# A change to a kernel

A Trainium2 kernel in raw Bass. Each change is traced through the code before it is run; then its result is given, and at the end why.

## The inputs

From the reference program:

~~~python
kernel_name = 'mk_xattn_ffn_d1_seqx_r4_0668e9'
~~~

The reference program's inputs, by name, type and shape:

~~~text
x: float32 [2, 1024, 256]
ctx_768: float32 [2, 77, 192]
L0_xattn_Wq: float32 [256, 512]
L0_xattn_Wk: float32 [192, 512]
L0_xattn_Wv: float32 [192, 512]
L0_xattn_Wo: float32 [512, 256]
L0_xattn_bo: float32 [256]
L0_ffn_w_gate: float32 [1024, 256]
L0_ffn_w_up: float32 [1024, 256]
L0_ffn_w_down: float32 [256, 1024]
~~~

## The kernel

This version passes the check below. Parts that the changes do not touch are left out, as marked.

~~~python
from contextlib import ExitStack
import concourse.bass as bass
from concourse import mybir
F32 = mybir.dt.float32
F32R = mybir.dt.float32r
F16 = mybir.dt.float16
BF16 = mybir.dt.bfloat16
ALU = mybir.AluOpType
ACT = mybir.ActivationFunctionType
AX_X = mybir.AxisListType.X
P = 128
B, S, D = 2, 1024, 256
CTX, DC = 77, 192
H, DH = 8, 64
INNER = H * DH
FF = 1024
PER_BATCH = S // P
TILES = B * PER_BATCH
KD = D // P
KC = 2
PC = DC // KC
HC = INNER // P
ROWS = H * CTX
HALF = ROWS // 2
PT = 5
PAD = PT * P
KF = FF // P
HF = FF // 2
LN_EPS = 1e-5
Q_EPS = 1e-5
SCALE = DH ** -0.5
QMAX = 127.0
F16_ZERO = 1536.0
MAGIC = float(2 ** 23 + 0x6600)
ROUND = float(3 * 2 ** 22)
XG = 4
NG = TILES // XG
WCH = 6
WC = 1024
TAIL = CTX - P // 2
WARM_UP = 7
SLOTS = 4
RING = 8
def build(nc, x, x_t, ctx_t, wq_t, wk, wv, wo, bo, wg_t, wu_t, wd_t, out):
    with ExitStack() as stack:
        def sb(name, shape, dt=F32):
            return stack.enter_context(nc.sbuf_tensor(name, shape, dt))
        def sem(name):
            return stack.enter_context(nc.semaphore(name))
        x_sb = sb("x_sb", [P, TILES, D])
        ctx_sb = sb("ctx_sb", [PC, KC, B * CTX])
        wq_sb = sb("wq_sb", [P, HC, D])
# ... lines 53 to 58 left out
        ident = sb("ident", [P, P])
        ident16 = sb("ident16", [P, P], F16)
        ones = sb("ones", [P, P])
        bias_row = sb("bias_row", [1, 32])
# ... lines 63 to 67 left out
        bw_hi = sb("bw_hi", [P, B, PT, D], F32R)
# ... lines 69 to 102 left out
        x_rounded = sb("x_rounded", [P, 2, D])
        xq_t = sb("xq_t", [P, 2, KD, P], BF16)
        g_relu = sb("g_relu", [P, 2, HF])
        g_sq = sb("g_sq", [P, 2, HF])
        h_sb = sb("h_sb", [P, 2, FF])
        h_least = sb("h_least", [P, TILES])
        h_unit_down = sb("h_unit_down", [P, TILES])
        h_amax = sb("h_amax", [P, 2])
        h_step = sb("h_step", [P, 2])
        h_mul = sb("h_mul", [P, 2])
        y_unit = sb("y_unit", [P, TILES])
        h_rounded = sb("h_rounded", [P, 2, FF])
        h_q = sb("h_q", [P, 2, FF], BF16)
        bank = [stack.enter_context(nc.psum_tensor(f"bank{n}", [P, 512], F32)) for n in range(8)]
        pt_ps = (bank[4][:, 0:3 * P], bank[5][:, 0:2 * P])
        PT_CUT = (slice(0, 3), slice(3, PT))
        ht_ps = bank[5][:, :].bitcast(F16)
        xq_ps = bank[6][:, 0:P].bitcast(F16)
        down_ps = (bank[7][:, 0:D], bank[4][:, 0:D])
        hq_t = w_sb[:, 0:2, :].rearrange("p c n -> p (c n)").bitcast(BF16).rearrange(
            "p (s k q) -> p s k q", s=SLOTS, k=KF)
        x_in = [sem(f"x_in{g}") for g in range(NG)]
        xt_in = [sem(f"xt_in{g}") for g in range(NG)]
        k_in, q_in, v_in, o_in = sem("k_in"), sem("q_in"), sem("v_in"), sem("o_in")
        w_in = [sem(f"w_in{n}") for n in range(3)]
        q_summed, q_meaned, q_centred = sem("q_summed"), sem("q_meaned"), sem("q_centred")
        ident_set, consts_set = sem("ident_set"), sem("consts_set")
        k_done, k_copied = sem("k_done"), sem("k_copied")
        v_done, v_copied, v_zeroed = sem("v_done"), sem("v_copied"), sem("v_zeroed")
        a_done, a_hi_done, a_lo_done = sem("a_done"), sem("a_hi_done"), sem("a_lo_done")
        bw_done, bw_hi_done, bw_lo_done = sem("bw_done"), sem("bw_hi_done"), sem("bw_lo_done")
        stats_done, mv_done, ve_done = sem("stats_done"), sem("mv_done"), sem("ve_done")
        rstd_done = sem("rstd_done")
# ... lines 136 to 150 left out
        xr_done, xqt_done, xqt_copied = sem("xr_done"), sem("xqt_done"), sem("xqt_copied")
        gate_up_done = sem("gate_up_done")
        relu_done, square_done, h_done = sem("relu_done"), sem("square_done"), sem("h_done")
        hamax_done, hstep_done, hmul_done = sem("hamax_done"), sem("hstep_done"), sem("hmul_done")
        yunit_done = sem("yunit_done")
        hr_done, hq_done = sem("hr_done"), sem("hq_done")
        ht_in = [sem(f"ht_in{u}") for u in range(2)]
        ht_done, ht_copied = sem("ht_done"), sem("ht_copied")
        down_done, y_done, stored = sem("down_done"), sem("y_done"), sem("stored")
        block = stack.enter_context(nc.Block())
        x_view = x.rearrange("b (p i) d -> p i b d", p=P)
        out_view = out.rearrange("b (p i) d -> p i b d", p=P)
        IG = XG // B
        def a_place(g):
            c, n = divmod(g, 4)
            first = n % 2 + 4 * (n // 2)
            return c, bank[(0, 1, 2, 3, 6, 7, 0, 1)[g]], slice(first, first + 3, 2)
        AG = 4 * KD
        def v_place(c):
            return bank[4 + c // 2][:, (c % 2) * B * CTX:(c % 2 + 1) * B * CTX]
        def v_blocks(n, e):
            rows = slice(e * DH, (e + 1) * DH)
            v = bank[4 + n][rows, 0:2 * B * CTX].rearrange("p (c b j) -> p c b j", c=2, b=B)
            place = v_diag[rows, :, 2 * n:2 * n + 2, :].rearrange("p b c r -> p c b r")
            return ((place[:, :, :, e * DH:(e + 1) * DH], v[:, :, :, 0:P // 2]),
                    (place[:, :, :, P + e * TAIL:P + (e + 1) * TAIL], v[:, :, :, P // 2:CTX]))
        BW_GROUPS = [(b, kt, min(2, PT - kt), bank[((7, 4, 5), (6, 6, 6))[b][kt // 2]]) for b in range(B) for kt in range(0, PT, 2)]
        BG = len(BW_GROUPS) // B
        def after(t, n):
            return not isinstance(t, int) or t >= n
        def inside(t):
            return not isinstance(t, int) or 0 <= t < TILES
        @block.sync
        def _(sp):
            sp.dma_start(wk_sb[:, :, :], wk.rearrange("(c p) n -> p c n", p=PC)).then_inc(k_in, 16)
            def load_x(g):
                for b in range(B):
                    sp.dma_start(x_sb[:, g * XG + b:(g + 1) * XG:B, :],
                                 x_view[:, g * IG:(g + 1) * IG, b, :]).then_inc(x_in[g], 16)
            def load_xt(g):
                sp.dma_start(xt_sb[:, g * XG:(g + 1) * XG, :, :].rearrange("p t k q -> p (t k q)"),
                             x_t[:, g * XG * D:(g + 1) * XG * D]).then_inc(xt_in[g], 16)
            def load_w(n, w):
                sp.dma_start(w_sb[:, 2 * n:2 * n + 2, :].rearrange("p c n -> p (c n)").rearrange(
                    "p (k m) -> p k m", m=w.shape[1]), w.rearrange("(k p) m -> p k m", p=P)).then_inc(w_in[n], 16)
            sp.dma_start(wq_sb[:, :, :], wq_t.rearrange("(c p) n -> p c n", p=P)).then_inc(q_in, 16)
            sp.dma_start(wv_sb[:, :, :], wv.rearrange("(c p) n -> p c n", p=PC)).then_inc(v_in, 16)
            load_xt(0)
            load_w(0, wg_t)
            load_x(0)
            sp.dma_start(wo_sb[:, :, :], wo.rearrange("(c p) n -> p c n", p=P)).then_inc(o_in, 16)
            sp.dma_start(bo_sb[:, :], bo.rearrange("(a n) -> a n", a=1)).then_inc(o_in, 16)
            load_w(1, wu_t)
            load_xt(1)
            load_x(1)
            load_w(2, wd_t)
            for g in range(2, NG):
                load_xt(g)
                load_x(g)
            def transpose_h(t, n):
                sp.wait_ge(hq_done, t + 1)
                if after(t, SLOTS):
                    sp.wait_ge(down_done, t - SLOTS + 1)
                sp.dma_start_transpose(hq_t[:, n, :, :], h_q[:, n % 2, :]).then_inc(ht_in[n % 2], 16)
            def store(t):
                sp.wait_ge(y_done, t + 1)
                sp.dma_start(out_view[:, t // B, t % B, :], x_sb[:, t, :]).then_inc(stored, 16)
            for t in range(TILES + 2):
                if t < TILES - 1:
                    transpose_h(t, t % SLOTS)
                if t >= 2:
                    store(t - 2)
            sp.wait_ge(stored, 16 * TILES)
        @block.gpsimd
        def _(pool):
            pool.memset(ident[:, :], 0.0).then_inc(ident_set, 1)
            pool.memset(ident16[:, :], 0.0).then_inc(ident_set, 1)
            pool.wait_ge(ident_set, 2)
            for m in (ident, ident16):
                pool.affine_select(out=m[:, :], in_=m[:, :], compare_op=ALU.not_equal, fill=1.0, base=0,
                                   pattern=[[-1, P]], channel_multiplier=1).then_inc(ident_set, 1)
# ... lines 232 to 239 left out
            def invert_std(g):
                tiles = slice(g * XG, (g + 1) * XG)
                pool.wait_ge(ve_done, g + 1)
                pool.tensor_tensor(rstd[:, tiles], var_eps[:, tiles], minus_half[:, tiles],
                                   ALU.pow).then_inc(rstd_done, 1)
            def normalise(t, u):
                pool.wait_ge(inv_done, t + 1)
                if after(t, 2):
                    pool.wait_ge(pt_done, 2 * t - 2)
                pool.tensor_tensor(probs[:, u, 0:HC * P].rearrange("p (h j) -> p h j", h=H),
                                   expd[:, u, :].rearrange("p (h j) -> p h j", h=H)[:, :, 0:P // 2],
                                   inv_sum[:, u, :].unsqueeze(2).to_broadcast([P, H, P // 2]), ALU.mult)
                pool.tensor_tensor(probs[:, u, HC * P:PAD].rearrange("p (c r) -> p c r", r=32)[:, :, 0:2 * TAIL]
                                   .rearrange("p c (e j) -> p c e j", e=2),
                                   expd[:, u, :].rearrange("p (c e j) -> p c e j", c=HC, e=2)[:, :, :, P // 2:CTX],
                                   inv_sum[:, u, :].rearrange("p (c e) -> p c e", e=2).unsqueeze(3)
                                   .to_broadcast([P, HC, 2, TAIL]), ALU.mult).then_inc(probs_done, 1)
            def split_x(t):
                if t >= RING:
                    pool.wait_ge(scores_done, t - RING + 1)
                if t % XG == 0:
                    pool.wait_ge(xt_in[t // XG], 16)
                pool.tensor_copy(xt_hi[:, t % RING, :, :], xt_sb[:, t, :, :]).then_inc(xt_hi_done, 1)
                pool.wait_ge(xt_hi_done, t + 1)
                pool.tensor_tensor(xt_lo[:, t % RING, :, :], xt_sb[:, t, :, :], xt_hi[:, t % RING, :, :].bitcast(F32),
                                   ALU.subtract).then_inc(xt_lo_done, 1)
            def centre(t):
                one = bass.ds(t, 1)
                pool.wait_ge(agg2_done, t + 1)
                pool.tensor_tensor(xc_sb[:, one, :], x_sb[:, one, :],
                                   mv2[:, one, 0:1].to_broadcast([P, 1, D]),
                                   ALU.subtract).then_inc(xc_done, 1)
            def invert_std2(half):
                tiles = slice(half * PER_BATCH, (half + 1) * PER_BATCH)
                pool.wait_ge(ve2_done, half + 1)
                pool.tensor_tensor(rstd2[:, tiles], var_eps2[:, tiles], minus_half[:, tiles],
                                   ALU.pow).then_inc(rstd2_done, 1)
            def round_w(n):
                one = bass.ds(n, 1)
                pool.tensor_scalar(w_sb[:, one, :], w_sb[:, one, :], w_scale[:, one], ROUND, ALU.mult,
                                   ALU.add).then_inc(w_rounded, 1)
            def round_h(t, u):
                pool.wait_ge(hmul_done, t + 1)
                if after(t, 2):
                    pool.wait_ge(hq_done, t - 1)
                pool.sem_inc(pool_waited, 1)
                pool.tensor_scalar(h_rounded[:, u, :], h_sb[:, u, :], h_mul[:, u:u + 1], MAGIC, ALU.mult,
                                   ALU.add).then_inc(hr_done, 1)
            def narrow_h(t, u, pair):
                pool.wait_ge(hr_done, t + 1)
                if after(t, 2):
                    pool.wait_ge(ht_in[u], pair * 16)
                pool.tensor_scalar(h_q[:, u, :], h_rounded[:, u, :], 1.0, -MAGIC, ALU.mult,
                                   ALU.add).then_inc(hq_done, 1)
            def round_x(t, u):
                one = bass.ds(t, 1)
                pool.wait_ge(xqt_done, t - 1)
                pool.tensor_scalar(x_rounded[:, u, :].unsqueeze(1), xc_sb[:, one, :], x_mul[:, one], MAGIC, ALU.mult,
                                   ALU.add).then_inc(xr_done, 1)
            def step(t, u):
                normalise(t, u)
                for ahead in SPLIT_IN[t]:
                    split_x(ahead)
                if after(t, 2):
                    centre(t - 2)
            SPLIT_IN = ((6, 7), (), (8, 9), (10, 11), (12,), (), (), (13,), (), (), (14,), (15,), (), (), (), ())
            for t in range(4):
                split_x(t)
            invert_std(0)
            for t in range(4, 6):
                split_x(t)
            step(0, 0)
            step(1, 1)
            invert_std(1)
            for t in range(2, TILES + 2):
                if t < TILES:
                    step(t, t % 2)
                else:
                    centre(t - 2)
                if t == 4 or t == 8:
# ... lines 320 to 333 left out
                    narrow_h(0, 0, 0)
            invert_std2(1)
            round_x(4, 0)
            round_h(1, 1)
            narrow_h(1, 1, 0)
            round_x(5, 1)
            pool.wait_ge(least_done, 2)
            for t in range(2, TILES):
                round_h(t, t % 2)
                if t < TILES - 1:
                    narrow_h(t, t % 2, t // 2)
                if inside(t + 4):
                    round_x(t + 4, t % 2)
        @block.scalar
        def _(act):
            act.dma_start(ctx_sb[:, :, :], ctx_t.rearrange("(c p) n -> p c n", p=PC)).then_inc(k_in, 16)
            def split_pt(t):
                for n in range(2):
                    act.wait_ge(pt_done, 2 * t + n + 1)
                    act.activation(pt_hi[:, PT_CUT[n], :], pt_ps[n].rearrange("p (k q) -> p k q", q=P),
                                   ACT.Copy).then_inc(pt_hi_done, 1)
            def round_bw(n):
                b, kt, count, ps = BW_GROUPS[n]
                act.wait_ge(bw_done, n + 1)
                act.activation(bw_hi[:, b, kt:kt + count, :].rearrange("p k d -> p (k d)"), ps[:, 0:count * D],
                               ACT.Copy).then_inc(bw_hi_done, 1)
            def exps(t, u):
                act.wait_ge(bias_done, t + 1)
                if after(t, 2):
                    act.wait_ge(probs_done, t - 1)
                for h in range(H):
                    ps = bank[2 * u + h // (H // 2)]
                    col = (h % (H // 2)) * CTX
                    last = act.activation(expd[:, u, h * CTX:(h + 1) * CTX], ps[:, col:col + CTX], ACT.Exp,
                                          bias=exp_bias[:, u, h:h + 1], scale=rstd[:, bass.ds(t, 1)],
                                          accum_out=exp_sum[:, u, h:h + 1])
                last.then_inc(exp_done, 1)
            def sum_w(n):
                act.wait_ge(w_in[n], 16)
                if n:
                    act.wait_ge(w_abs_done, 1)
                act.activation(h_rounded[:, :, :].rearrange("p u f -> p (u f)"), w_sb[:, 2 * n:2 * n + 2, :].rearrange("p c n -> p (c n)"),
                               ACT.Abs, accum_out=w_sum[:, n:n + 1]).then_inc(w_abs_done, 1)
            def step(t, u):
                split_pt(t)
                if inside(t + 2):
                    exps(t + 2, u)
            act.wait_ge(k_done, 1)
            act.activation(kv_t[:, 0:3, :], bank[6][:, 0:3 * B * CTX].rearrange("p (c n) -> p c n", c=3),
                           ACT.Copy).then_inc(k_copied, 1)
            act.activation(kv_t[:, 3, :], bank[7][:, 0:B * CTX], ACT.Copy).then_inc(k_copied, 1)
            act.wait_ge(v_done, 1)
            act.wait_ge(v_zeroed, 1)
            for e in range(2):
                for place, ps in v_blocks(0, e):
                    act.activation(place, ps, ACT.Copy).then_inc(v_copied, 1)
            for g in range(AG):
                c, ps, heads = a_place(g)
                act.wait_ge(a_done, g + 1)
                act.activation(a_hi[:, :, c, :].rearrange("p b (h j) -> p h b j", h=H)[:, heads],
                               ps[:, 0:2 * B * CTX].rearrange("p (h b j) -> p h b j", h=2, b=B),
                               ACT.Copy).then_inc(a_hi_done, 1)
            sum_w(0)
            exps(0, 0)
            exps(1, 1)
            step(0, 0)
            round_bw(BG)
            step(1, 1)
            round_bw(BG + 1)
            round_bw(BG + 2)
            sum_w(2)
            step(2, 0)
            step(3, 1)
            with act.Fori(2, 6) as pair:
                step(2 * pair, 0)
                step(2 * pair + 1, 1)
            def gate_relu(t, f):
                act.wait_ge(gate_up_done, 2 * t + f + 1)
                if after(t, 1):
                    act.wait_ge(square_done, 2 * t + f - 1)
                act.activation(g_relu[:, f, :], bank[2 * f][:, :], ACT.Relu).then_inc(relu_done, 1)
            def gate_square(t, f):
                act.wait_ge(relu_done, 2 * t + f + 1)
                if after(t, 1):
                    act.wait_ge(h_done, 2 * t + f - 1)
                act.activation(g_sq[:, f, :], g_relu[:, f, :], ACT.Square).then_inc(square_done, 1)
            def copy_last_ht():
                act.wait_ge(ht_done, 1)
                act.wait_ge(down_done, TILES - SLOTS)
                act.activation(hq_t[:, SLOTS - 1, :, :].rearrange("p k q -> p (k q)"), ht_ps, ACT.Copy,
                               bias=-F16_ZERO).then_inc(ht_copied, 1)
            def copy_xqt(t, u):
                act.wait_ge(xqt_done, t + 1)
                if after(t, 2):
                    act.wait_ge(gate_up_done, 2 * t - 2)
                act.activation(xq_t[:, u, :, :].rearrange("p k q -> p (k q)"), xq_ps, ACT.Copy,
                               bias=-F16_ZERO).then_inc(xqt_copied, 1)
            def ff_step(t, u):
                if inside(t + 2):
                    gate_relu(t + 2, 0)
                if inside(t + 2):
                    gate_square(t + 2, 0)
                if inside(t + 3):
                    copy_xqt(t + 3, 1 - u)
                if inside(t + 2):
                    gate_relu(t + 2, 1)
                if inside(t + 2):
                    gate_square(t + 2, 1)
            step(TILES - 4, 0)
            copy_xqt(0, 0)
            step(TILES - 3, 1)
            split_pt(TILES - 2)
            gate_relu(0, 0)
            gate_square(0, 0)
            copy_xqt(1, 1)
            gate_relu(0, 1)
            gate_square(0, 1)
            split_pt(TILES - 1)
            for t in range(-1, 2):
                ff_step(t, t % 2)
            with act.Fori(1, PER_BATCH - 2) as pair:
                ff_step(2 * pair, 0)
                ff_step(2 * pair + 1, 1)
            for t in range(TILES - 4, TILES):
                ff_step(t, t % 2)
            copy_last_ht()
        @block.vector
        def _(dve):
            def ln_stats(g):
                for t in range(g * XG, (g + 1) * XG):
                    tile_stats(t)
                gather_stats(g)
            def tile_stats(t):
                if t % XG == 0:
                    dve.wait_ge(x_in[t // XG], 16 * B)
                dve.bn_stats(stats[:, t, :], x_sb[:, t, :]).then_inc(stats_done, 1)
            def gather_stats(g):
                for t in range(g * XG, (g + 1) * XG):
                    dve.wait_ge(stats_done, t + 1)
                    dve.bn_aggr(mv[:, t, :], stats[:, t, :]).then_inc(mv_done, 1)
                dve.wait_ge(mv_done, (g + 1) * XG)
                dve.tensor_scalar(var_eps[:, g * XG:(g + 1) * XG], mv[:, g * XG:(g + 1) * XG, 1], LN_EPS, None,
                                  ALU.add).then_inc(ve_done, 1)
            def centre_q():
                dve.wait_ge(q_in, 16)
                dve.tensor_reduce(wq_sum[:, :], wq_sb[:, :, :], AX_X, ALU.add).then_inc(q_summed, 1)
                dve.wait_ge(q_summed, 1)
                dve.tensor_scalar(wq_mean[:, :], wq_sum[:, :], 1.0 / D, None, ALU.mult).then_inc(q_meaned, 1)
                dve.wait_ge(q_meaned, 1)
                for c in range(HC):
                    dve.tensor_scalar(wq_sb[:, c, :], wq_sb[:, c, :], wq_mean[:, c:c + 1], SCALE, ALU.subtract,
                                      ALU.mult).then_inc(q_centred, 1)
            def score_max(t, u):
                dve.wait_ge(scores_done, t + 1)
                if after(t, 2):
                    dve.wait_ge(exp_done, t - 1)
                for n in range(2):
                    last = dve.tensor_reduce(neg_max[:, u, n * H // 2:(n + 1) * H // 2],
                                             bank[2 * u + n][:, 0:HALF].rearrange("p (h j) -> p h j", j=CTX),
                                             AX_X, ALU.max, negate=True)
                last.then_inc(max_done, 1)
            def scale_max(t, u):
                dve.wait_ge(max_done, t + 1)
                if isinstance(t, int) and t % XG == 0:
                    dve.wait_ge(rstd_done, t // XG + 1)
                dve.tensor_scalar(exp_bias[:, u, :], neg_max[:, u, :], rstd[:, bass.ds(t, 1)], None,
                                  ALU.mult).then_inc(bias_done, 1)
            def invert(t, u):
                dve.wait_ge(exp_done, t + 1)
                dve.reciprocal(inv_sum[:, u, :], exp_sum[:, u, :]).then_inc(inv_done, 1)
            def split_pt(t):
                for n in range(2):
                    dve.wait_ge(pt_hi_done, 2 * t + n + 1)
                    dve.tensor_tensor(pt_lo[:, PT_CUT[n], :], pt_ps[n].rearrange("p (k q) -> p k q", q=P),
                                      pt_hi[:, PT_CUT[n], :].bitcast(F32), ALU.subtract).then_inc(pt_lo_done, 1)
            def split_bw(n):
                b, kt, count, ps = BW_GROUPS[n]
                hi, lo = (m[:, b, kt:kt + count, :].rearrange("p k d -> p (k d)") for m in (bw_hi, bw_lo))
                if n < BG:
                    dve.wait_ge(bw_done, n + 1)
                    dve.tensor_copy(hi, ps[:, 0:count * D]).then_inc(bw_hi_done, 1)
                dve.wait_ge(bw_hi_done, n + 1)
                dve.tensor_tensor(lo, ps[:, 0:count * D], hi.bitcast(F32), ALU.subtract).then_inc(bw_lo_done, 1)
            def residual(t, u):
                one = bass.ds(t, 1)
                dve.wait_ge(attn_done, t + 1)
                dve.tensor_tensor(x_sb[:, one, :], x_sb[:, one, :], bank[7][:, 0:D].unsqueeze(1),
                                  ALU.add).then_inc(x1_done, 1)
            def residual_stats(t, u):
                dve.wait_ge(x1_done, t + 1)
                dve.bn_stats(stats2[:, u, :].unsqueeze(1), x_sb[:, bass.ds(t, 1), :]).then_inc(stats2_done, 1)
            def aggregate(t, u):
                dve.wait_ge(stats2_done, t + 1)
                dve.bn_aggr(mv2[:, bass.ds(t, 1), :].rearrange("p a b -> p (a b)"), stats2[:, u, :]
                            ).then_inc(agg2_done, 1)
            def add_eps(half):
                tiles = slice(half * PER_BATCH, (half + 1) * PER_BATCH)
                dve.wait_ge(agg2_done, (half + 1) * PER_BATCH)
                dve.tensor_scalar(var_eps2[:, tiles], mv2[:, tiles, 1], LN_EPS, None, ALU.add).then_inc(ve2_done, 1)
            def magnitude(t):
                one = bass.ds(t, 1)
                dve.wait_ge(xc_done, t + 1)
                dve.tensor_reduce(x_amax[:, one], xc_sb[:, one, :], AX_X, ALU.max,
                                  apply_absolute_value=True).then_inc(xamax_done, 1)
            def clip_w(n):
                one = bass.ds(n, 1)
                dve.wait_ge(w_rounded, n + 1)
                dve.tensor_scalar(w_q[:, one, :], w_sb[:, one, :], ROUND, 1.0, ALU.subtract,
                                  ALU.min).then_inc(w_clipped, 1)
            def clip_w_below(n):
                one = bass.ds(n, 1)
                dve.wait_ge(w_clipped, n + 1)
                dve.tensor_scalar(w_q[:, one, :], w_q[:, one, :], -1.0, None, ALU.max).then_inc(w_quantised, 1)
            def step(t, u):
                if inside(t + 1):
                    invert(t + 1, 1 - u)
                if after(t, 1):
                    residual(t - 1, 1 - u)
                if t == 1:
                    split_bw(BG + 1)
                split_pt(t)
                if t < 2:
                    split_bw(BG + 2 * t)
                if after(t, 1):
                    residual_stats(t - 1, 1 - u)
                if after(t, 2):
                    magnitude(t - 2)
                if after(t, 1):
                    aggregate(t - 1, 1 - u)
                if inside(t + 3):
                    score_max(t + 3, 1 - u)
                    scale_max(t + 3, 1 - u)
            def quantiser_x(half):
                tiles = slice(half * PER_BATCH, (half + 1) * PER_BATCH)
                base = 8 * half
                dve.wait_ge(xamax_done, (half + 1) * PER_BATCH)
                dve.wait_ge(rstd2_done, half + 1)
                dve.tensor_tensor(x_step[:, tiles], x_amax[:, tiles], rstd2[:, tiles], ALU.mult).then_inc(xcoef, 1)
                dve.wait_ge(xcoef, base + 1)
                dve.tensor_scalar(x_step[:, tiles], x_step[:, tiles], Q_EPS, None, ALU.max).then_inc(xcoef, 1)
                dve.wait_ge(xcoef, base + 2)
                dve.reciprocal(x_inv[:, tiles], x_step[:, tiles]).then_inc(xcoef, 1)
                dve.tensor_tensor(x_step2[:, tiles], x_step[:, tiles], x_step[:, tiles], ALU.mult).then_inc(xcoef, 1)
                dve.wait_ge(xcoef, base + 4)
                dve.scalar_tensor_tensor(x_mul[:, tiles], x_inv[:, tiles], QMAX, rstd2[:, tiles], ALU.mult,
                                         ALU.mult).then_inc(xcoef, 1)
                dve.scalar_tensor_tensor(h_unit[:, tiles], x_step2[:, tiles], w_gain[:, 0:1], x_step[:, tiles],
                                         ALU.mult, ALU.mult).then_inc(xcoef, 1)
                dve.wait_ge(xcoef, base + 6)
                dve.reciprocal(x_inv[:, tiles], h_unit[:, tiles]).then_inc(xcoef, 1)
                dve.tensor_scalar(h_unit_down[:, tiles], h_unit[:, tiles], w_mean[:, 2:3], None,
                                  ALU.mult).then_inc(xcoef, 1)
                dve.wait_ge(xcoef, base + 8)
                dve.tensor_scalar(h_least[:, tiles], x_inv[:, tiles], Q_EPS, None, ALU.mult).then_inc(least_done, 1)
                dve.wait_ge(least_done, half + 1)
# ... lines 589 to 591 left out
            for e in range(2):
                for place, ps in v_blocks(1, e):
                    dve.tensor_copy(place, ps).then_inc(v_copied, 1)
            for g in range(AG):
                c, ps, heads = a_place(g)
                hi, lo = (m[:, :, c, :].rearrange("p b (h j) -> p h b j", h=H)[:, heads] for m in (a_hi, a_lo))
                dve.wait_ge(a_hi_done, g + 1)
                dve.tensor_tensor(lo, ps[:, 0:2 * B * CTX].rearrange("p (h b j) -> p h b j", h=2, b=B),
                                  hi.bitcast(F32), ALU.subtract).then_inc(a_lo_done, 1)
            ln_stats(0)
            score_max(0, 0)
# ... lines 603 to 621 left out
            dve.wait_ge(w_sum_done, 1)
            dve.tensor_scalar(w_mean[:, 0:3], bank[6][:, 0:3], 1.0 / (FF * D), Q_EPS, ALU.mult,
                              ALU.max).then_inc(w_consts, 1)
            dve.wait_ge(w_consts, 1)
# ... lines 626 to 631 left out
            def round_x(t, u):
                one = bass.ds(t, 1)
                if after(t, 2):
                    dve.wait_ge(xqt_done, t - 1)
                dve.tensor_scalar(x_rounded[:, u, :].unsqueeze(1), xc_sb[:, one, :], x_mul[:, one], MAGIC, ALU.mult,
                                  ALU.add).then_inc(xr_done, 1)
            def gated(t, u, f):
                dve.wait_ge(square_done, 2 * t + f + 1)
                if f == 0 and after(t, 2):
                    dve.wait_ge(hr_done, t - 1)
                dve.tensor_tensor(h_sb[:, u, f * HF:(f + 1) * HF], bank[2 * f + 1][:, :], g_sq[:, f, :],
                                  ALU.mult).then_inc(h_done, 1)
            def magnitude_h(t, u):
                dve.wait_ge(h_done, 2 * t + 2)
                dve.tensor_reduce(h_amax[:, u:u + 1], h_sb[:, u, :], AX_X, ALU.max,
                                  apply_absolute_value=True).then_inc(hamax_done, 1)
            def step_h(t, u):
                dve.wait_ge(hamax_done, t + 1)
                dve.tensor_scalar(h_step[:, u:u + 1], h_amax[:, u:u + 1], h_least[:, bass.ds(t, 1)], 1.0 / QMAX,
                                  ALU.max, ALU.mult).then_inc(hstep_done, 1)
            def invert_step_h(t, u):
                dve.wait_ge(hstep_done, t + 1)
                if after(t, 2):
                    dve.wait_ge(hr_done, t - 1)
                dve.reciprocal(h_mul[:, u:u + 1], h_step[:, u:u + 1]).then_inc(hmul_done, 1)
            def unit_y(t, u):
                dve.tensor_scalar(y_unit[:, bass.ds(t, 1)], h_step[:, u:u + 1], h_unit_down[:, bass.ds(t, 1)], None,
                                  ALU.mult).then_inc(yunit_done, 1)
            def finish(t, u):
                one = bass.ds(t, 1)
                dve.wait_ge(yunit_done, t + 1)
                dve.wait_ge(down_done, t + 1)
                dve.scalar_tensor_tensor(x_sb[:, one, :], down_ps[u].unsqueeze(1), y_unit[:, one],
                                         x_sb[:, one, :], ALU.mult, ALU.add).then_inc(y_done, 1)
            def ff_step(t, u):
                if inside(t + 1) and after(t, -1):
                    gated(t + 1, 1 - u, 1)
                if inside(t + 1) and after(t, -1):
                    magnitude_h(t + 1, 1 - u)
                if after(t, 3):
                    finish(t - 3, 1 - u)
                if inside(t + 1) and after(t, -1):
                    step_h(t + 1, 1 - u)
                if inside(t + 2):
                    gated(t + 2, u, 0)
                if inside(t + 1) and after(t, -1):
                    invert_step_h(t + 1, 1 - u)
                if inside(t + 1) and after(t, -1):
                    unit_y(t + 1, 1 - u)
            for t in range(5, 12):
                step(t, t % 2)
                if t < 8:
                    tile_stats(2 * XG + t)
                if t == 7:
                    gather_stats(3)
# ... lines 687 to 696 left out
            for t in range(12, TILES):
# ... lines 698 to 701 left out
                if t == 14:
                    ff_step(-2, 0)
            ff_step(-1, 1)
            last_u = (TILES - 1) % 2
            residual(TILES - 1, last_u)
            residual_stats(TILES - 1, last_u)
            magnitude(TILES - 2)
            aggregate(TILES - 1, last_u)
            add_eps(1)
            ff_step(0, 0)
            magnitude(TILES - 1)
            quantiser_x(1)
            ff_step(1, 1)
            ff_step(2, 0)
            with dve.Fori(1, PER_BATCH - 2) as pair:
                ff_step(2 * pair + 1, 1)
                ff_step(2 * pair + 2, 0)
            for t in range(TILES - 3, TILES):
                ff_step(t, t % 2)
            for t in range(TILES - 3, TILES):
                finish(t, t % 2)
        @block.tensor
        def _(pe):
            W2 = B * CTX
            def project(w, places, done):
                for c in range(HC):
                    for k in range(KC):
                        last = pe.matmul(places[c], w[:, k, c * P:(c + 1) * P], ctx_sb[:, k, :],
                                         start=(k == 0), stop=(k == KC - 1))
                last.then_inc(done, 1)
            def project_values(groups):
                for n in groups:
                    b, first, count, ps = BW_GROUPS[n]
                    if n > BG:
                        pe.wait_ge(bw_lo_done, n)
                    for kt in range(first, first + count):
                        o = ps[:, (kt - first) * D:(kt - first + 1) * D]
                        if kt < HC:
                            last = pe.matmul(o, v_diag[:, b, kt, 0:P], wo_sb[:, kt, :], start=True, stop=True)
                        else:
                            for c in range(HC):
                                last = pe.matmul(o[32 * c:32 * c + 32, :], v_diag[:, b, c, P:P + 32], wo_sb[:, c, :],
                                                 start=True, stop=(c > 0))
                            last = pe.matmul(o[0:32, :], bias_row[:, :], bo_sb[:, :], start=False, stop=True)
                    last.then_inc(bw_done, 1)
            def scores(t, u):
                pe.wait_ge(xt_lo_done, t + 1)
# ... lines 749 to 751 left out
                for left, rights in ((xt_hi, (a_hi, a_lo)), (xt_lo, (a_hi,))):
                    for k in range(KD):
                        for right in rights:
# ... lines 755 to 758 left out
                            n += 1
                last.then_inc(scores_done, 1)
            def transpose_p(t, u):
                pe.wait_ge(probs_done, t + 1)
                if after(t, 1):
                    pe.wait_ge(pt_lo_done, 2 * t)
                for n in range(2):
                    for k in range(PT_CUT[n].start, PT_CUT[n].stop):
                        q = (k - PT_CUT[n].start) * P
                        last = pe.transpose(pt_ps[n][:, q:q + P], probs[:, u, k * P:(k + 1) * P], ident[:, :])
                    last.then_inc(pt_done, 1)
            def attend(t, u):
                pe.wait_ge(pt_hi_done, 2 * t + 2)
                if after(t, 1):
                    pe.wait_ge(x1_done, t)
                if isinstance(t, int) and t < 2:
                    pe.wait_ge(bw_lo_done, BG * (t + 1))
                n = 0
                for left, rights in ((pt_hi, (bw_hi, bw_lo)), (pt_lo, (bw_hi,))):
                    if left is pt_lo:
                        pe.wait_ge(pt_lo_done, 2 * t + 2)
                    for k in range(PT):
                        for right in rights:
                            last = pe.matmul(bank[7][:, 0:D], left[:, k, :], right[:, u, k, :],
                                             start=(n == 0), stop=(n == 3 * PT - 1))
                            n += 1
                last.then_inc(attn_done, 1)
            def step(t, u):
                transpose_p(t, u)
                if inside(t + 3):
                    scores(t + 3, 1 - u)
                if isinstance(t, int) and t == 1:
                    project_values([BG + 2])
                if isinstance(t, int) and t == 0:
                    project_values([BG])
                attend(t, u)
                if isinstance(t, int) and t == 0:
                    project_values([BG + 1])
# ... lines 797 to 805 left out
            for pair in range(0, AG, 2):
                if pair == 6:
                    pe.wait_ge(a_lo_done, 2)
                for n in range(2):
                    for g in (pair, pair + 1):
# ... lines 811 to 815 left out
                        if n:
                            last.then_inc(a_done, 1)
            pe.wait_ge(a_lo_done, AG)
            scores(0, 0)
# ... lines 820 to 824 left out
            scores(2, 0)
            pe.wait_ge(bw_lo_done, BG)
            step(0, 0)
            step(1, 1)
# ... lines 829 to 832 left out
            pe.wait_ge(w_abs1_done, 1)
            pe.matmul(bank[6][:, 0:3], ones[:, :], w_sum[:, 0:3], start=True, stop=True).then_inc(w_sum_done, 1)
            step(5, 1)
            for t in range(6, 12):
                step(t, t % 2)
            def transpose_xq(t, u):
                pe.wait_ge(xr_done, t + 1)
                if after(t, 1):
                    pe.wait_ge(xqt_copied, t)
                for k in range(KD):
                    half_words = x_rounded[:, u, k * P:(k + 1) * P].bitcast(F16)[:, 0:2 * P:2]
                    last = pe.transpose(xq_ps[:, k * P:(k + 1) * P], half_words, ident16[:, :])
                last.then_inc(xqt_done, 1)
            def gate_up(t, u, f):
                if f == 0:
                    pe.wait_ge(xqt_copied, t + 1)
                if after(t, 1):
                    pe.wait_ge(h_done, 2 * t + f - 1)
                for m in range(2):
                    for k in range(KD):
                        last = pe.matmul(bank[2 * f + m][:, :], xq_t[:, u, k, :],
                                         w_q[:, 2 * m + k, f * HF:(f + 1) * HF],
                                         start=(k == 0), stop=(k == KD - 1))
                last.then_inc(gate_up_done, 1)
            def transpose_last_h():
                pe.wait_ge(hr_done, TILES)
                for k in range(KF):
                    half_words = h_rounded[:, 1, k * P:(k + 1) * P].bitcast(F16)[:, 0:2 * P:2]
                    last = pe.transpose(ht_ps[:, k * P:(k + 1) * P], half_words, ident16[:, :])
                last.then_inc(ht_done, 1)
            def down(t, n, pair):
                if isinstance(t, int) and t == TILES - 1:
                    pe.wait_ge(ht_copied, 1)
                else:
                    pe.wait_ge(ht_in[n % 2], (pair + 1) * 16)
                if after(t, 2):
                    pe.wait_ge(y_done, t - 1)
                for k in range(KF):
                    rhs = w_q[:, 4 + k // 4, (k % 4) * D:(k % 4 + 1) * D]
                    last = pe.matmul(down_ps[n % 2], hq_t[:, n, k, :], rhs, start=(k == 0), stop=(k == KF - 1))
                last.then_inc(down_done, 1)
            def ff_step(t, n, pair):
                u = n % 2
                if inside(t + 2):
                    gate_up(t + 2, u, 0)
                if inside(t + 3):
                    transpose_xq(t + 3, 1 - u)
                if inside(t + 2):
                    gate_up(t + 2, u, 1)
                if after(t, 2):
                    down(t - 2, (n - 2) % SLOTS, pair - 1)
            transpose_p(TILES - 4, 0)
            scores(TILES - 1, 1)
# ... lines 886 to 897 left out
            transpose_p(TILES - 1, 1)
            gate_up(1, 1, 0)
            transpose_xq(2, 0)
            attend(TILES - 1, 1)
            gate_up(1, 1, 1)
            pe.wait_ge(pt_lo_done, 2 * TILES)
            ff_step(0, 0, 0)
            pe.wait_ge(x1_done, TILES)
            pe.wait_ge(w_quantised, WCH)
            for t in range(1, 4):
                ff_step(t, t, t // 2)
            with pe.Fori(1, TILES // SLOTS - 1) as quad:
                for n in range(SLOTS):
                    ff_step(quad * SLOTS + n, n, quad * 2 + n // 2)
            for t in range(TILES - 4, TILES):
                ff_step(t, t % SLOTS, t // 2)
            transpose_last_h()
            for t in range(TILES - 2, TILES):
                down(t, t % SLOTS, t // 2)
def kernel(x, ctx_768, L0_xattn_Wq, L0_xattn_Wk, L0_xattn_Wv, L0_xattn_Wo, L0_xattn_bo,
           L0_ffn_w_gate, L0_ffn_w_up, L0_ffn_w_down):
    import numpy as np
    import concourse.bacc as bacc
    from concourse.bass_utils import run_bass_kernel_spmd
    ctx = np.asarray(ctx_768)
    arrays = {
        "x": np.asarray(x),
        "x_t": np.asarray(x).reshape(B, P, PER_BATCH, KD, P).transpose(4, 2, 0, 3, 1).reshape(P, TILES * D),
        "ctx_t": ctx.transpose(2, 0, 1).reshape(DC, B * CTX),
        "wq_t": np.asarray(L0_xattn_Wq).T,
        "wk": np.asarray(L0_xattn_Wk),
        "wv": np.asarray(L0_xattn_Wv),
        "wo": np.asarray(L0_xattn_Wo),
        "bo": np.asarray(L0_xattn_bo),
        "wg_t": np.asarray(L0_ffn_w_gate).T,
        "wu_t": np.asarray(L0_ffn_w_up).T,
        "wd_t": np.asarray(L0_ffn_w_down).T,
    }
    arrays = {k: np.ascontiguousarray(a) for k, a in arrays.items()}
    nc = bacc.Bacc("TRN2", target_bir_lowering=False, num_devices=1)
    ins = [nc.dram_tensor(k, a.shape, F32, kind="ExternalInput").ap() for k, a in arrays.items()]
    out = nc.dram_tensor("out", (B, S, D), F32, kind="ExternalOutput").ap()
    build(nc, *ins, out)
    return run_bass_kernel_spmd(nc, [arrays], core_ids=[0]).results[0]["out"]
~~~

## The check

Each version is built for the chip and then run in the instruction-level simulator with its race detector on. The run must end, and the outputs must be finite and agree with the reference within bounds. A version can fail by a data race, a semaphore race, a deadlock, NaN or inf, wrong values, a read of memory that it has not written, or a refusal by the build. The simulator fills memory that was never written with NaN and refuses most reads of bytes that still belong to an earlier tile.

## Change 1, to the kernel above

~~~diff
--- before.py
+++ after.py
@@ -40,6 +40,7 @@
 TAIL = CTX - P // 2
 WARM_UP = 7
 SLOTS = 4
+FIRST_LATE = TILES - 2
 RING = 8
 def build(nc, x, x_t, ctx_t, wq_t, wk, wv, wo, bo, wg_t, wu_t, wd_t, out):
     with ExitStack() as stack:
@@ -116,9 +117,8 @@
         bank = [stack.enter_context(nc.psum_tensor(f"bank{n}", [P, 512], F32)) for n in range(8)]
         pt_ps = (bank[4][:, 0:3 * P], bank[5][:, 0:2 * P])
         PT_CUT = (slice(0, 3), slice(3, PT))
-        ht_ps = bank[5][:, :].bitcast(F16)
+        ht_ps = [bank[2 * u][:, :].bitcast(F16) for u in range(2)]
         xq_ps = bank[6][:, 0:P].bitcast(F16)
-        down_ps = (bank[7][:, 0:D], bank[4][:, 0:D])
         hq_t = w_sb[:, 0:2, :].rearrange("p c n -> p (c n)").bitcast(BF16).rearrange(
             "p (s k q) -> p s k q", s=SLOTS, k=KF)
         x_in = [sem(f"x_in{g}") for g in range(NG)]
@@ -176,6 +176,13 @@
                     (place[:, :, :, P + e * TAIL:P + (e + 1) * TAIL], v[:, :, :, P // 2:CTX]))
         BW_GROUPS = [(b, kt, min(2, PT - kt), bank[((7, 4, 5), (6, 6, 6))[b][kt // 2]]) for b in range(B) for kt in range(0, PT, 2)]
         BG = len(BW_GROUPS) // B
+        def ff_place(t, f):
+            j = 2 * t + f
+            n = j % 2 if j < 4 else (j - 2) % 3
+            return bank[2 * n][:, :], bank[2 * n + 1][:, :]
+        def last_in_place(t, f):
+            j = 2 * t + f
+            return j - 2 if j < 4 else -1 if j == 4 else j - 3
         def after(t, n):
             return not isinstance(t, int) or t >= n
         def inside(t):
@@ -216,7 +223,7 @@
                 sp.wait_ge(y_done, t + 1)
                 sp.dma_start(out_view[:, t // B, t % B, :], x_sb[:, t, :]).then_inc(stored, 16)
             for t in range(TILES + 2):
-                if t < TILES - 1:
+                if t < FIRST_LATE:
                     transpose_h(t, t % SLOTS)
                 if t >= 2:
                     store(t - 2)
@@ -302,11 +309,11 @@
                     split_x(ahead)
                 if after(t, 2):
                     centre(t - 2)
-            SPLIT_IN = ((6, 7), (), (8, 9), (10, 11), (12,), (), (), (13,), (), (), (14,), (15,), (), (), (), ())
+            SPLIT_IN = ((7, 8), (), (9, 10), (11, 12), (13,), (), (14,), (), (), (), (), (15,), (), (), (), ())
             for t in range(4):
                 split_x(t)
             invert_std(0)
-            for t in range(4, 6):
+            for t in range(4, 7):
                 split_x(t)
             step(0, 0)
             step(1, 1)
@@ -340,7 +347,7 @@
             pool.wait_ge(least_done, 2)
             for t in range(2, TILES):
                 round_h(t, t % 2)
-                if t < TILES - 1:
+                if t < FIRST_LATE:
                     narrow_h(t, t % 2, t // 2)
                 if inside(t + 4):
                     round_x(t + 4, t % 2)
@@ -352,11 +359,6 @@
                     act.wait_ge(pt_done, 2 * t + n + 1)
                     act.activation(pt_hi[:, PT_CUT[n], :], pt_ps[n].rearrange("p (k q) -> p k q", q=P),
                                    ACT.Copy).then_inc(pt_hi_done, 1)
-            def round_bw(n):
-                b, kt, count, ps = BW_GROUPS[n]
-                act.wait_ge(bw_done, n + 1)
-                act.activation(bw_hi[:, b, kt:kt + count, :].rearrange("p k d -> p (k d)"), ps[:, 0:count * D],
-                               ACT.Copy).then_inc(bw_hi_done, 1)
             def exps(t, u):
                 act.wait_ge(bias_done, t + 1)
                 if after(t, 2):
@@ -397,10 +399,7 @@
             exps(0, 0)
             exps(1, 1)
             step(0, 0)
-            round_bw(BG)
             step(1, 1)
-            round_bw(BG + 1)
-            round_bw(BG + 2)
             sum_w(2)
             step(2, 0)
             step(3, 1)
@@ -411,16 +410,16 @@
                 act.wait_ge(gate_up_done, 2 * t + f + 1)
                 if after(t, 1):
                     act.wait_ge(square_done, 2 * t + f - 1)
-                act.activation(g_relu[:, f, :], bank[2 * f][:, :], ACT.Relu).then_inc(relu_done, 1)
+                act.activation(g_relu[:, f, :], ff_place(t, f)[0], ACT.Relu).then_inc(relu_done, 1)
             def gate_square(t, f):
                 act.wait_ge(relu_done, 2 * t + f + 1)
                 if after(t, 1):
                     act.wait_ge(h_done, 2 * t + f - 1)
                 act.activation(g_sq[:, f, :], g_relu[:, f, :], ACT.Square).then_inc(square_done, 1)
-            def copy_last_ht():
-                act.wait_ge(ht_done, 1)
-                act.wait_ge(down_done, TILES - SLOTS)
-                act.activation(hq_t[:, SLOTS - 1, :, :].rearrange("p k q -> p (k q)"), ht_ps, ACT.Copy,
+            def copy_ht(t):
+                act.wait_ge(ht_done, t - FIRST_LATE + 1)
+                act.wait_ge(down_done, t - SLOTS + 1)
+                act.activation(hq_t[:, t % SLOTS, :, :].rearrange("p k q -> p (k q)"), ht_ps[t % 2], ACT.Copy,
                                bias=-F16_ZERO).then_inc(ht_copied, 1)
             def copy_xqt(t, u):
                 act.wait_ge(xqt_done, t + 1)
@@ -449,14 +448,10 @@
             gate_relu(0, 1)
             gate_square(0, 1)
             split_pt(TILES - 1)
-            for t in range(-1, 2):
+            for t in range(-1, TILES):
                 ff_step(t, t % 2)
-            with act.Fori(1, PER_BATCH - 2) as pair:
-                ff_step(2 * pair, 0)
-                ff_step(2 * pair + 1, 1)
-            for t in range(TILES - 4, TILES):
-                ff_step(t, t % 2)
-            copy_last_ht()
+            for t in range(FIRST_LATE, TILES):
+                copy_ht(t)
         @block.vector
         def _(dve):
             def ln_stats(g):
@@ -509,9 +504,8 @@
             def split_bw(n):
                 b, kt, count, ps = BW_GROUPS[n]
                 hi, lo = (m[:, b, kt:kt + count, :].rearrange("p k d -> p (k d)") for m in (bw_hi, bw_lo))
-                if n < BG:
-                    dve.wait_ge(bw_done, n + 1)
-                    dve.tensor_copy(hi, ps[:, 0:count * D]).then_inc(bw_hi_done, 1)
+                dve.wait_ge(bw_done, n + 1)
+                dve.tensor_copy(hi, ps[:, 0:count * D]).then_inc(bw_hi_done, 1)
                 dve.wait_ge(bw_hi_done, n + 1)
                 dve.tensor_tensor(lo, ps[:, 0:count * D], hi.bitcast(F32), ALU.subtract).then_inc(bw_lo_done, 1)
             def residual(t, u):
@@ -639,7 +633,7 @@
                 dve.wait_ge(square_done, 2 * t + f + 1)
                 if f == 0 and after(t, 2):
                     dve.wait_ge(hr_done, t - 1)
-                dve.tensor_tensor(h_sb[:, u, f * HF:(f + 1) * HF], bank[2 * f + 1][:, :], g_sq[:, f, :],
+                dve.tensor_tensor(h_sb[:, u, f * HF:(f + 1) * HF], ff_place(t, f)[1], g_sq[:, f, :],
                                   ALU.mult).then_inc(h_done, 1)
             def magnitude_h(t, u):
                 dve.wait_ge(h_done, 2 * t + 2)
@@ -661,19 +655,19 @@
                 one = bass.ds(t, 1)
                 dve.wait_ge(yunit_done, t + 1)
                 dve.wait_ge(down_done, t + 1)
-                dve.scalar_tensor_tensor(x_sb[:, one, :], down_ps[u].unsqueeze(1), y_unit[:, one],
+                dve.scalar_tensor_tensor(x_sb[:, one, :], bank[7][:, 0:D].unsqueeze(1), y_unit[:, one],
                                          x_sb[:, one, :], ALU.mult, ALU.add).then_inc(y_done, 1)
             def ff_step(t, u):
                 if inside(t + 1) and after(t, -1):
                     gated(t + 1, 1 - u, 1)
-                if inside(t + 1) and after(t, -1):
-                    magnitude_h(t + 1, 1 - u)
                 if after(t, 3):
                     finish(t - 3, 1 - u)
                 if inside(t + 1) and after(t, -1):
-                    step_h(t + 1, 1 - u)
+                    magnitude_h(t + 1, 1 - u)
                 if inside(t + 2):
                     gated(t + 2, u, 0)
+                if inside(t + 1) and after(t, -1):
+                    step_h(t + 1, 1 - u)
                 if inside(t + 1) and after(t, -1):
                     invert_step_h(t + 1, 1 - u)
                 if inside(t + 1) and after(t, -1):
@@ -712,11 +706,7 @@
             magnitude(TILES - 1)
             quantiser_x(1)
             ff_step(1, 1)
-            ff_step(2, 0)
-            with dve.Fori(1, PER_BATCH - 2) as pair:
-                ff_step(2 * pair + 1, 1)
-                ff_step(2 * pair + 2, 0)
-            for t in range(TILES - 3, TILES):
+            for t in range(2, TILES):
                 ff_step(t, t % 2)
             for t in range(TILES - 3, TILES):
                 finish(t, t % 2)
@@ -846,30 +836,30 @@
             def gate_up(t, u, f):
                 if f == 0:
                     pe.wait_ge(xqt_copied, t + 1)
-                if after(t, 1):
-                    pe.wait_ge(h_done, 2 * t + f - 1)
+                if last_in_place(t, f) >= 0:
+                    pe.wait_ge(h_done, last_in_place(t, f) + 1)
                 for m in range(2):
                     for k in range(KD):
-                        last = pe.matmul(bank[2 * f + m][:, :], xq_t[:, u, k, :],
+                        last = pe.matmul(ff_place(t, f)[m], xq_t[:, u, k, :],
                                          w_q[:, 2 * m + k, f * HF:(f + 1) * HF],
                                          start=(k == 0), stop=(k == KD - 1))
                 last.then_inc(gate_up_done, 1)
-            def transpose_last_h():
-                pe.wait_ge(hr_done, TILES)
+            def transpose_h(t):
+                pe.wait_ge(hr_done, t + 1)
                 for k in range(KF):
-                    half_words = h_rounded[:, 1, k * P:(k + 1) * P].bitcast(F16)[:, 0:2 * P:2]
-                    last = pe.transpose(ht_ps[:, k * P:(k + 1) * P], half_words, ident16[:, :])
+                    half_words = h_rounded[:, t % 2, k * P:(k + 1) * P].bitcast(F16)[:, 0:2 * P:2]
+                    last = pe.transpose(ht_ps[t % 2][:, k * P:(k + 1) * P], half_words, ident16[:, :])
                 last.then_inc(ht_done, 1)
             def down(t, n, pair):
-                if isinstance(t, int) and t == TILES - 1:
-                    pe.wait_ge(ht_copied, 1)
+                if t >= FIRST_LATE:
+                    pe.wait_ge(ht_copied, t - FIRST_LATE + 1)
                 else:
                     pe.wait_ge(ht_in[n % 2], (pair + 1) * 16)
-                if after(t, 2):
-                    pe.wait_ge(y_done, t - 1)
+                if after(t, 1):
+                    pe.wait_ge(y_done, t)
                 for k in range(KF):
                     rhs = w_q[:, 4 + k // 4, (k % 4) * D:(k % 4 + 1) * D]
-                    last = pe.matmul(down_ps[n % 2], hq_t[:, n, k, :], rhs, start=(k == 0), stop=(k == KF - 1))
+                    last = pe.matmul(bank[7][:, 0:D], hq_t[:, n, k, :], rhs, start=(k == 0), stop=(k == KF - 1))
                 last.then_inc(down_done, 1)
             def ff_step(t, n, pair):
                 u = n % 2
@@ -904,16 +894,13 @@
             ff_step(0, 0, 0)
             pe.wait_ge(x1_done, TILES)
             pe.wait_ge(w_quantised, WCH)
-            for t in range(1, 4):
-                ff_step(t, t, t // 2)
-            with pe.Fori(1, TILES // SLOTS - 1) as quad:
-                for n in range(SLOTS):
-                    ff_step(quad * SLOTS + n, n, quad * 2 + n // 2)
-            for t in range(TILES - 4, TILES):
+            for t in range(1, FIRST_LATE + 1):
                 ff_step(t, t % SLOTS, t // 2)
-            transpose_last_h()
-            for t in range(TILES - 2, TILES):
-                down(t, t % SLOTS, t // 2)
+            transpose_h(TILES - 2)
+            ff_step(TILES - 1, (TILES - 1) % SLOTS, (TILES - 1) // 2)
+            down(TILES - 2, (TILES - 2) % SLOTS, (TILES - 2) // 2)
+            transpose_h(TILES - 1)
+            down(TILES - 1, (TILES - 1) % SLOTS, (TILES - 1) // 2)
 def kernel(x, ctx_768, L0_xattn_Wq, L0_xattn_Wk, L0_xattn_Wv, L0_xattn_Wo, L0_xattn_bo,
            L0_ffn_w_gate, L0_ffn_w_up, L0_ffn_w_down):
     import numpy as np
~~~

### Trace

1. The diff, hunk by hunk.
   - `FIRST_LATE = 14`.
   - `ht_ps` becomes banks 0 and 2; `down_ps` (banks 7 and 4) is removed.
   - `ff_place` and `last_in_place` are new and rotate gate/up over bank pairs.
   - SP sends only tiles 0..13 through the transposing DMA.
   - Pool gets a new `SPLIT_IN`, a prologue split up to tile 6, and `narrow_h` for t < 14.
   - ACT loses `round_bw`, reads `ff_place(...)[0]`, gets `copy_ht(t)`, and its feed-forward loop is unrolled.
   - DVE `split_bw` copies every hi part; `gated` reads `ff_place(...)[1]`; `finish` reads bank 7; `ff_step` is reordered; its loop is unrolled.
   - PE has new `gate_up` waits and places, `transpose_h(t)`, `down` on bank 7 only, and a new tail.

2. Rotation arithmetic, with j = 2t+f. For j = 0,1,2,3 the pair is 0,1,0,1; for j = 4,5,6,7,8 it is 2,0,1,2,0. Pair 0 is banks 0/1, pair 1 banks 2/3, pair 2 banks 4/5. Previous users: j=5 has j=2 (returned 5-3=2), j=6 has 3, j=7 has 4, j=4 has none (-1). A middle value, j=17, is pair 0 with previous user 14, also pair 0. The last, j=31, is pair 2 with previous user 28, also pair 2. The table is consistent.

3. Is `h_done >= last+1` enough for both banks? DVE issues `gated(t+1,·,1)` then `gated(t+2,·,0)`, so `h_done` counts j in order. `gated` waits `square_done >= j+1`, `gate_square` waits `relu_done >= j+1`, and that relu read the gate bank. One count therefore covers ACT's read of the gate bank and DVE's of the up bank. ACT's buffers keep their own waits: `gate_relu` on `square_done >= j-1`, `gate_square` on `h_done >= j-1`.

4. Does j=4 enter banks 4/5 too early? It has no `h_done` wait and those banks held `pt_ps`. `gate_up(2,·,0)` is the first work of `ff_step(0, 0, 0)`, and `pe.wait_ge(pt_lo_done, 2 * TILES)` stands before it. The DVE subtract behind that count itself waited for `pt_hi_done`, so ACT's read is finished too. The BW groups in banks 4/5 were finished before `step(0, 0)` by `bw_lo_done >= BG`.

5. Bank 7 for every down product. `down(t)` now waits `y_done >= t`, i.e. `finish(t-1)` has read the bank. `down(0)` is issued in PE `ff_step(2)`, after `x1_done >= 16`, so the last residual read is over.

6. Can this single bank deadlock? `finish(s-3)` sits in DVE `ff_step(s)` behind `gated(s+1,1)`, whose `gate_up` is in PE `ff_step(s-1)`. `down(s-3)` is the last item of PE `ff_step(s-1)` and needs `finish(s-4)`, one DVE step earlier. For s=8: `down(5)` needs y_done 5 (`finish(4)`, DVE step 7), and `gate_up(9,1)`, j=19, needs h_done 17 (j=16, `gated(8,0)`, DVE step 6). Its `transpose_xq(10)` needs `round_x(10)`, after Pool's `round_h(6)`, whose multiplier is from DVE step 5. All edges go backwards.

7. DVE reorder. `gated(s+2,0)` now precedes `step_h(s+1)`. It waits `hr_done >= s+1`, i.e. `round_h(s)`, whose `hmul_done` came in DVE step s-1. `step_h` still waits `hamax_done`, `invert_step_h` waits `hstep_done`, and `unit_y` follows that wait. At s=0, `gated(2,0)` needs `gate_up(2,·,0)`, which needs nothing from `step_h(1)`. Pool's `least_done >= 2` comes from `quantiser_x(1)`, between DVE steps 0 and 1, as before. No cycle here.

8. Late tiles. `narrow_h` runs for 0..13, giving 14 `hq_done`. `round_h(15)` waits `hq_done >= 14`: met exactly. SP issues seven transposes per `ht_in`, totalling 112; `down(12)` and `down(13)` wait (6+1)*16 = 112. Two increments of one `ht_in` cannot overlap, because `narrow_h(t)` waits for tile t-2's DMA before SP may issue tile t's.

9. `transpose_h(14)` reads `h_rounded` slot 0, written by `round_h(14)` and never overwritten; tile 15 uses slot 1. Eight blocks of 128 fp16 values fill 1024, exactly a 2 KiB bank. It writes bank 0, last used by j=29 (27%3=0), i.e. tile 14 f=1. `hr_done >= 15` implies hmul of 14, then `h_done >= 30`, so j=29 was read. Tile 15 writes bank 2, last used by j=30 (28%3=1); `hr_done >= 16` implies `h_done >= 32`. Both are free. The Trainium skill's PSUM page says 2-byte transposes write aligned pairs correctly at unit step with even length, which this output is.

10. `copy_ht(14)` fills slot 2 after `down_done >= 11` (tile 10, slot 2); `copy_ht(15)` fills slot 3 after `down_done >= 12` (tile 11). `down(14)` waits `ht_copied >= 1`, `down(15)` waits 2. PE tail: `ff_step(14)` does `down(12)`, then transpose 14, `down(13)`, `down(14)`, transpose 15, `down(15)`. DVE `finish(11)` precedes `magnitude_h(15)` and needs `down(11)`, in PE step 13. `finish(12)` is in DVE step 15, then 13, 14, 15. `down(15)` needs y_done 15, from `finish(14)`. The tail drains.

11. BW rounding. Removed with `round_bw`: ACT's three `bw_done` waits. `split_bw(n)` now waits `bw_done >= n+1`, copies, waits `bw_hi_done`, subtracts. n=3: PE projects before `attend(0)`; DVE has already done `split_pt(0)`, which `attend(0)` needs. n=4: PE waits `bw_lo_done >= 4`, from DVE step 0; DVE reaches `split_bw(4)` after `residual(0)`, and `attend(0)` precedes the projection. n=5: PE waits 5, from DVE's `split_bw(4)` before `split_pt(1)`. `attend(1)` waits 6. No circle, and `sum_w(2)` has its own waits. DVE copying PSUM to `bw_hi` was already the form for n < 3.

12. `SPLIT_IN` covers 7..15 once each, after 0..6. Ring reuse: tile 8 in step 0 waits `scores_done >= 1`; 9 and 10 in step 2 wait 2 and 3; 12 in step 3 waits 5, which is `scores(4)` in PE step 1, needing only `probs_done` 2. Tile 13 waits `scores(5)`, PE step 2. Tile 15 is split in Pool step 11, while PE's `scores(15)` follows `transpose_p(12)`, which needs Pool step 12. Parts of `scores` are left out, but its printed `xt_lo_done` wait is satisfied in order.

13. Names and static values. Every `gated`, `gate_relu`, `gate_up` and `down` call now has an integer t, because the feed-forward dynamic loops are gone, so comparisons in `ff_place` and `t >= FIRST_LATE` are legal. No printed line still uses `down_ps`, `round_bw` or `copy_last_ht`; the left-out lines cannot be checked.

14. Weighing. No fault followed from any step. The riskiest new accesses are j=4 into banks 4/5, closed by `pe.wait_ge(pt_lo_done, 2 * TILES)`, and the lone bank 7, closed by `pe.wait_ge(y_done, t)`. The forecast is a pass, with residual risk in unseen lines.

Verdict before the run: it passes the check (chance of passing: 90 in 100).

### Result

The version passed the check.

## Why change 1 passed

A near version failed with a data race:

~~~text
PsumBankConflict: PSUM bank conflict (core 0): Activation READ(bank6) and the earlier PE WRITE(bank6) both use PSUM bank 6, partitions 0-31, and nothing orders them: the earlier instruction is PE instruction #648 and engine Activation is only synchronized with PE instructions through #636.
Prior Instruction I-2490 :  PE Matmult out=[dt.float32@bank6_set+256:[[512, 128], [1, 256]]] in=[dt.bfloat16@w_q_set+5888:[[6144, 128], [1, 256]], dt.bfloat16@w_sb_set+1920:[[12288, 128], [1, 128]]] start_tensor_calc=False stop_tensor_calc=True tile_size=(128, 128) tile_position=(0, 0)  update:S[down_done]++1
[cut]
~~~

From that version to this one:

~~~diff
--- before.py
+++ after.py
@@ -120,5 +120,4 @@
         ht_ps = [bank[2 * u][:, :].bitcast(F16) for u in range(2)]
         xq_ps = bank[6][:, 0:P].bitcast(F16)
-        down_ps = (bank[7][:, 0:D], bank[6][:, D:2 * D])
         hq_t = w_sb[:, 0:2, :].rearrange("p c n -> p (c n)").bitcast(BF16).rearrange(
             "p (s k q) -> p s k q", s=SLOTS, k=KF)
@@ -657,17 +656,17 @@
                 dve.wait_ge(yunit_done, t + 1)
                 dve.wait_ge(down_done, t + 1)
-                dve.scalar_tensor_tensor(x_sb[:, one, :], down_ps[u].unsqueeze(1), y_unit[:, one],
+                dve.scalar_tensor_tensor(x_sb[:, one, :], bank[7][:, 0:D].unsqueeze(1), y_unit[:, one],
                                          x_sb[:, one, :], ALU.mult, ALU.add).then_inc(y_done, 1)
             def ff_step(t, u):
                 if inside(t + 1) and after(t, -1):
                     gated(t + 1, 1 - u, 1)
-                if inside(t + 1) and after(t, -1):
-                    magnitude_h(t + 1, 1 - u)
                 if after(t, 3):
                     finish(t - 3, 1 - u)
                 if inside(t + 1) and after(t, -1):
-                    step_h(t + 1, 1 - u)
+                    magnitude_h(t + 1, 1 - u)
                 if inside(t + 2):
                     gated(t + 2, u, 0)
+                if inside(t + 1) and after(t, -1):
+                    step_h(t + 1, 1 - u)
                 if inside(t + 1) and after(t, -1):
                     invert_step_h(t + 1, 1 - u)
@@ -857,9 +856,9 @@
                 else:
                     pe.wait_ge(ht_in[n % 2], (pair + 1) * 16)
-                if after(t, 2):
-                    pe.wait_ge(y_done, t - 1)
+                if after(t, 1):
+                    pe.wait_ge(y_done, t)
                 for k in range(KF):
                     rhs = w_q[:, 4 + k // 4, (k % 4) * D:(k % 4 + 1) * D]
-                    last = pe.matmul(down_ps[n % 2], hq_t[:, n, k, :], rhs, start=(k == 0), stop=(k == KF - 1))
+                    last = pe.matmul(bank[7][:, 0:D], hq_t[:, n, k, :], rhs, start=(k == 0), stop=(k == KF - 1))
                 last.then_inc(down_done, 1)
             def ff_step(t, n, pair):
~~~

The easiest place to break was the home of the down product. `ff_place` now takes banks 4 and 5 as its third pair, so `bank[4][:, 0:D]` is no longer free.

The near version put odd tiles in `bank[6][:, D:2 * D]`. Bank 6 also holds `xq_ps`, columns 0 to 127. PE issues `transpose_xq(t + 3)`, four matmuls of `gate_up(t + 2, u, 1)`, then eight of `down`. The read is `copy_xqt`, the only ACT read of bank 6 in the feed-forward part; its wait on `xqt_done` covers only the transpose: #636 plus 4 plus 8 gives #648, the named down write. Nothing orders that write with the ACT read.

The columns differ, but the rule goes by bank. The message reports bank 6, partitions 0-31. The Trainium skill's PSUM page says two engines in one bank and quadrant at once raise `PSUM_COLLISION`, disjoint columns included.

This version writes every down product to `bank[7][:, 0:D]`. In the feed-forward part its only other user is DVE `finish`. `pe.wait_ge(y_done, t)` makes `down(t)` wait for `finish(t-1)`, and `finish` waits `down_done >= t + 1`. The earlier attention use is closed by `pe.wait_ge(x1_done, TILES)`. No chip run of either version is shown.

The trace in hindsight. The forecast was right. Steps 5 and 6 decided it: bank 7 alone, `y_done >= t`, and no circle. Steps 2 to 4 close the rotation and step 9 the late transposes; their numbers recount correctly.

One step is false. Step 12 says `scores(4)` is "needing only `probs_done` 2"; `transpose_p(1)` before it also waits `pt_lo_done >= 2`, and `scores(4)` itself waits `xt_lo_done >= 5`.

Step 11 rested partly on left-out lines, since the calls of the first DVE steps are not printed; step 12 on the unseen part of `scores`. The pass settles both doubts for the simulator, and step 13's about leftover names.

To carry over. When a change moves a matmul result to another PSUM bank, list every engine that uses any column of that bank in the same phase, and find the wait that orders each with the new write.
